# A change to a kernel

A Trainium2 kernel in raw Bass. Each change is traced through the code before it is run; then its result is given, and at the end why.

## The inputs

The reference program's inputs, by name, type and shape:

~~~text
x: float32 [3125, 256]
src: int32 [100000]
dst: int32 [100000]
edge_weight: float32 [100000]
L0_gnn_wq: float32 [256, 256]
L0_gnn_bq: float32 [256]
L0_gnn_wk: float32 [256, 256]
L0_gnn_bk: float32 [256]
L0_gnn_wv: float32 [256, 256]
L0_gnn_bv: float32 [256]
L0_gnn_ws: float32 [256, 256]
L0_gnn_bs: float32 [256]
L0_gnn_we: float32 [1, 1]
L0_gnn_be: float32 [1]
L0_gnn_g1: float32 [256]
L0_gnn_b1: float32 [256]
L0_gnn_g2: float32 [256]
L0_gnn_b2: float32 [256]
L0_gnn_w_ff1: float32 [256, 512]
L0_gnn_b_ff1: float32 [512]
L0_gnn_w_ff2: float32 [512, 256]
L0_gnn_b_ff2: float32 [256]
L0_ffn_router_w: float32 [32, 256]
L0_ffn_router_b: float32 [32]
L0_ffn_W1: float32 [32, 256, 64]
L0_ffn_b1: float32 [32, 64]
L0_ffn_W2: float32 [32, 64, 256]
L0_ffn_b2: float32 [32, 256]
~~~

## The kernel

This version passes the check below. Parts that the changes do not touch are left out, as marked.

~~~python
import concourse.bass as bass
from concourse import mybir
from contextlib import ExitStack
F32 = mybir.dt.float32
BF16 = mybir.dt.bfloat16
I32 = mybir.dt.int32
U32 = mybir.dt.uint32
ALU = mybir.AluOpType
ACT = mybir.ActivationFunctionType
AX = mybir.AxisListType.X
N, D, E = 3125, 256, 100000
FF = 2 * D
NEXP, HID = 32, 64
EPS = 1e-5
RSQRT = float(0x5F3759DF)
NEWTON = 3
P = 128
TILE = 125
NT = N // TILE
KH = D // P
CHUNK = 128
SUB = 2
PC = 8
PP = 98
EROW = PC * CHUNK
NC = PP * PC
SPAN = SUB * CHUNK
PS = PC // SUB
NS = PP * PS
WIN = 5
NW = N // WIN
STEPS = -(-E // SPAN) + NW - 1
GROUP = 2
GC = GROUP * SUB
LOADG = 4
BODY = 2 * LOADG
NG = -(-STEPS // (BODY * GROUP)) * BODY
TURNS = NG // BODY
SLOTS = NG * GROUP
SBLK = SLOTS // P
LO = 128
ROW = NT * LO
DIST = 5
TABW = 2 * CHUNK + 3 * CHUNK // 2
BIG = 1e30
MAGIC = 12582912.0
SHIFT = 30.0
SCALE = float(D) ** -0.5
MT = (N + NEXP * (P - 1)) // P
ZROWS = MT * P // TURNS
XROW = HID + 1
W_ROW = KH * HID + D + 1
SCH = [(c, min(512, ROW - c)) for c in range(0, ROW, 512)]
TRG = [(g, min(4, NT - g)) for g in range(0, NT, 4)]
class Order:
    def __init__(self, eng, sem, per=None):
        self.eng, self.sem, self.per, self.base, self.n = eng, sem, per, 0, 0
    def begin(self, t):
        self.base, self.n = t * self.per, 0
    def end(self):
        assert self.n == self.per, (self.n, self.per)
    def __call__(self, ins, mark=None):
        ins.then_inc(self.sem, 1)
        self.n += 1
        self.eng.wait_ge(self.sem, self.base + self.n)
        if mark is not None:
            self.eng.sem_inc(mark, 1)
def gnn_moe(nc, x, src, dst, edge_weight, wq, bq, wk, bk, wv, bv, ws, bs, we, be, g1, b1, g2, b2,
            w_ff1, b_ff1, w_ff2, b_ff2, router_w, router_b, W1, eb1, W2, eb2, out):
    ctx = ExitStack()
    with ctx:
        def sb(name, shape, dt=F32):
            return ctx.enter_context(nc.sbuf_tensor(name, shape, dt))
        def sem(name):
            return ctx.enter_context(nc.semaphore(name))
        def sem2(name):
            return [sem(name + "0"), sem(name + "1")]
        edge_tab = nc.dram_tensor("edge_tab", [NC, TABW], F32)
        term_rows = nc.dram_tensor("term_rows", [3, SLOTS * SUB, CHUNK], BF16)
        dist_dram = nc.dram_tensor("dist_dram", [DIST, LO], BF16)
        last_lin = nc.dram_tensor("last_lin", [NW], U32)
        adj = nc.dram_tensor("adj", [SLOTS * WIN, ROW], F32)
        xs_dram = nc.dram_tensor("xs_dram", [MT * P, D], F32)
        ys_dram = nc.dram_tensor("ys_dram", [MT * P, D], F32)
        w_dram = nc.dram_tensor("w_dram", [NEXP * P, W_ROW], F32)
        q_dram = nc.dram_tensor("q_dram", [NT, P, KH * TILE], F32)
# ... lines 87 to 94 left out
        before = sb("before", [P, P])
# ... lines 96 to 102 left out
        rw_sb = sb("rw_sb", [P, KH, NEXP])
# ... lines 104 to 112 left out
        row = {k: v[0] for k, v in rows.items()}
        kT = sb("kT", [P, KH, NT, LO])
        V_buf = sb("V", [P, NT * D])
        V = V_buf[0:TILE, :].rearrange("p (t d) -> p t d", d=D)
        x1 = sb("x1", [TILE, NT, D])
        ARENA = 21888
        arena = sb("arena", [P, ARENA])
        at = [0]
        def view(cols, rows_=P):
            at[0] += cols
            assert at[0] <= ARENA, at[0]
            return arena[0:rows_, at[0] - cols:at[0]]
# ... lines 125 to 147 left out
        STAGES = 4
# ... lines 149 to 151 left out
        LOADW = LOADG * GC * CHUNK
# ... lines 153 to 156 left out
        Z = view(2 * ROW).rearrange("p (s c) -> p s c", s=2)
        PT = view(2 * NT * TILE).rearrange("p (s j d) -> p s j d", s=2, j=NT)
        at[0] = 0
        def two(*shape):
            n = 2
            for d in shape:
                n *= d
            v = view(n)
            if len(shape) == 1:
                return v.rearrange("p (s c) -> p s c", s=2)
            return v.rearrange("p (s a c) -> p s a c", s=2, a=shape[0])
        gT, x1T, xfT = two(FF // P, TILE), two(KH, TILE), two(KH, TILE)
        x1c, xf = two(D), two(D)
        x_all = view(NT * D, TILE).rearrange("p (t d) -> p t d", d=D)
        xf_all = x_all
        owner = view(MT * NEXP).rearrange("p (j e) -> p j e", e=NEXP)
        RT = NT * NEXP
        k_flat = kT[:, :, :, :].rearrange("p k j l -> p (k j l)")
        lg, work, hot, total, upto, fresh = (k_flat[:, i * RT:(i + 1) * RT] for i in range(6))
        by_tile = lambda ap: ap.rearrange("p (t e) -> p t e", e=NEXP)
        by_exp = lambda ap: ap.rearrange("p (e t) -> p e t", t=NT)
        ES = 8
        xs, ws_e = (V_buf[:, a:a + ES * n].rearrange("p (s c) -> p s c", s=ES) for a, n in ((0, D), (ES * D, W_ROW + 1)))
        xsT, hid, ys = (view(ES * n).rearrange("p (s c) -> p s c", s=ES) for n in (KH * P, P, D))
# ... lines 181 to 194 left out
        qs = sb("qs", [P, 2, KH, TILE])
        qT = sb("qT", [P, 2, KH, TILE])
        st = sb("st", [TILE, NT, 6])
        st2 = sb("st2", [TILE, NT, 6])
        mean = sb("mean", [TILE, NT])
        var = sb("var", [TILE, NT])
        dif = sb("dif", [TILE, NT])
        rstd = sb("rstd", [TILE, NT])
# ... lines 203 to 209 left out
        yt = sb("yt", [TILE, D])
# ... lines 211 to 220 left out
        bank = [ctx.enter_context(nc.psum_tensor(f"bank{i}", [P, 512], F32)) for i in range(8)]
        XLOADS = 5
# ... lines 223 to 226 left out
        dve_mark, pool_mark = sem("dve_mark"), sem("pool_mark")
        dve_ord, diag_set, rows_bc, dist_set = sem("dve_ord"), sem("diag_set"), sem("rows_bc"), sem("dist_set")
# ... lines 229 to 235 left out
        nodes_in = [sem(f"nodes_in{i}") for i in range(XLOADS)]
        excluded, xb_set = sem("excluded"), sem("xb_set")
# ... lines 238 to 246 left out
         x1_ready) = (sem(n) for n in (
            "gidx_set", "s_ready", "s_used", "nmax_set", "e_ready", "p_ready", "front_ord", "tr_ready", "pt_ready",
            "attn_done", "o_used", "back_ord", "x1_ready"))
        x_in = [sem(f"x_in{i}") for i in range(XLOADS)]
        n1_ord, y2_ord, x1n_set = sem("n1_ord"), sem("y2_ord"), sem("x1n_set")
        (x1c_set, x1T_ps, x1T_set, f1_ps, g_set, f2_ps, y2_used, xf_set, xfc_set, xfT_ps, xfT_set, lg_ps,
         lg_set) = (sem(n) for n in (
            "x1c_set", "x1T_ps", "x1T_set", "f1_ps", "g_set", "f2_ps", "y2_used", "xf_set", "xfc_set", "xfT_ps", "xfT_set",
            "lg_ps", "lg_set"))
        (zeros_set, xs_zeroed, w_made, hot_set, ranks_ps, own_set, pos_set, xs_stored, ones_row, oidx_set, xsT_ps, xsT_set,
         hid_ps, hid_set, o_ps, ys_set, gathered, o_set, out_done) = (sem(n) for n in (
            "zeros_set", "xs_zeroed", "w_made", "hot_set", "ranks_ps", "own_set", "pos_set", "xs_stored", "ones_row", "oidx_set",
            "xsT_ps", "xsT_set", "hid_ps", "hid_set", "o_ps", "ys_set", "gathered", "o_set", "out_done"))
        xs_in, w_in, ys_stored = ([sem(f"{n}{q}") for q in range(ES)] for n in ("xs_in", "w_in", "ys_stored"))
        o_in = [sem(f"o_in{i}") for i in range(XLOADS)]
        NWB = NW // TILE
        NCONST = 7
        x_t = x.rearrange("(t p) d -> p t d", p=TILE)
        xs_v, ys_v = (v.ap().rearrange("(j p) d -> p j d", p=P) for v in (xs_dram, ys_dram))
        out_t = out.rearrange("(t p) d -> p t d", p=TILE)
        adj_v = adj.ap().rearrange("(s d) (h l) -> (d h) s l", d=WIN, l=LO)
        q_v = q_dram.ap().rearrange("t p c -> p t c")
        edge_tab_v = edge_tab.ap().rearrange("(p k) c -> p k c", k=PC)
        def node_tile(v, t):
            return v[:, bass.ds(t, 1), :].rearrange("p t d -> p (t d)")
        KV_FIRST = 3
        def skewed(eng, front, back, pause=None):
            def pair(i):
                front(2 * i + 1, 1, i)
                back(2 * i, 0, i)
                front(2 * i + 2, 0, i + 1)
                back(2 * i + 1, 1, i)
            front(0, 0, 0)
            pair(0)
            begin = 1
            if pause:
                with eng.Fori(begin, KV_FIRST) as i:
                    pair(i)
                begin = KV_FIRST
                pause()
            with eng.Fori(begin, NT // 2) as i:
                pair(i)
            back(NT - 1, 0, NT // 2)
        def pipeline(eng, *stages, n=NT, per=2):
            most = max(lag for _, lag in stages)
            begin = -(-(most + 3) // per)
            end = n // per
            def at_time(i, r):
                for step, lag in stages:
                    c = r - lag
                    if not (isinstance(i, int) and not 0 <= per * i + c < n):
                        step(per * i + c, c % per, i + c // per)
            for t in range(per * begin):
                at_time(t // per, t % per)
            with eng.Fori(begin, end) as i:
                for r in range(per):
                    at_time(i, r)
            for t in range(per * end, n + most):
                at_time(t // per, t % per)
        def staged(norm_, front, back):
            def step(t, s, u, v):
                if not (isinstance(t, int) and t + 1 >= NT):
                    front(t + 1, 1 - s, v)
                if not (isinstance(t, int) and t + 2 >= NT):
                    norm_(t + 2, s, u + 1)
                back(t, s, u)
# ... lines 313 to 318 left out
        def each(eng, step):
            for t in range(3):
                step(t, t % 2, t // 2)
            with eng.Fori(1, NT // 2) as i:
                step(2 * i + 1, 1, i)
                step(2 * i + 2, 0, i + 1)
        def turns(eng, step):
            def turn(i):
                for j in range(BODY):
                    step(i * BODY + j, j, i)
            turn(0)
            with eng.Fori(1, TURNS - 1) as i:
                turn(i)
            turn(TURNS - 1)
        def wait_from(eng, s, value):
            if not (isinstance(value, int) and value <= 0):
                eng.wait_ge(s, value)
        def product_bank(j):
            return bank[j % 2 + 4 * (j % STAGES // 2)]
        def j_bank(first, s):
            return first + s % 2
# ... lines 340 to 360 left out
        def _(sp):
# ... lines 362 to 393 left out
            def load_rows(n, s):
                sp.dma_start(dist_rows[2:DIST, s, :], term_rows.ap().rearrange("c i e -> c (i e)")[
                    :, bass.ds(n * LOADW, LOADW)]).then_inc(rows_in[s], 16)
            sp.wait_ge(terms_stored, 16 * SUB * SBLK)
            sp.wait_ge(tabT_done, SBLK)
# ... lines 399 to 401 left out
            def put(g, j, i):
                if j == 0:
                    sp.dma_start(xs_dram.ap()[bass.ds(i * ZROWS, ZROWS), :], zeros[0:ZROWS, 0:D]).then_inc(xs_zeroed, 16)
                if j % LOADG == 2 and not (isinstance(i, int) and i == TURNS - 1):
                    sp.wait_ge(dist_done, g + 2)
                    load_rows(2 * i + j // LOADG + 2, j // LOADG)
                sp.wait_ge(sums_ready, g + 1)
                sp.dma_start(adj_v[:, bass.ds(g * GROUP, GROUP), :],
                             stage[0:TILE, j % STAGES, :, :]).then_inc(stored[j % STAGES], 16)
            turns(sp, put)
            def load_q(t, s, u):
                wait_from(sp, s_ready, len(SCH) * (t - 1))
                sp.dma_start(qT[:, s, :, :].rearrange("p k t -> p (k t)"),
                             q_v[:, bass.ds(t, 1), :].rearrange("p t c -> p (t c)")).then_inc(q_in[s], 16)
                if isinstance(t, int):
                    for dst_ap, src_ap in w_parts[2 * t:2 * t + 2]:
                        sp.dma_start(dst_ap, src_ap, allow_slow_non_contiguous=True).then_inc(w_made, 16)
# ... lines 419 to 421 left out
            sp.wait_ge(x1_ready, NT)
            for i in range(XLOADS):
                c = slice(i * NT // XLOADS, (i + 1) * NT // XLOADS)
                sp.dma_start(x_all[:, c, :], x_t[:, c, :]).then_inc(x_in[i], 16)
            sp.wait_ge(xs_stored, 16 * NT)
            def load_xs(j, s, u):
                wait_from(sp, xsT_ps, j - ES + 1)
                sp.dma_start(xs[:, s, :], node_tile(xs_v, j)).then_inc(xs_in[s], 16)
            def put_ys(j, s, u):
                sp.wait_ge(ys_set, j + 1)
                sp.dma_start(node_tile(ys_v, j), ys[:, s, :]).then_inc(ys_stored[s], 16)
            pipeline(sp, (load_xs, 0), (put_ys, 6), n=MT, per=ES)
            for i in range(XLOADS):
                c = slice(i * NT // XLOADS, (i + 1) * NT // XLOADS)
                sp.wait_ge(o_set, i + 1)
                sp.dma_start(out_t[:, c, :], x1[:, c, :]).then_inc(out_done, 16)
            sp.wait_ge(out_done, 16 * XLOADS)
        @block.gpsimd
        def _(pool):
            nc.gpsimd.memset(ident[:, :], 0.0).then_inc(pool_ord, 1)
            nc.gpsimd.memset(before[:, :], 1.0).then_inc(pool_ord, 1)
            nc.gpsimd.memset(zeros[:, :], 0.0).then_inc(zeros_set, 1)
            pool.wait_ge(pool_ord, 2)
            nc.gpsimd.affine_select(out=ident[:, :], in_=ident[:, :], compare_op=ALU.not_equal, fill=1.0, base=0,
                                    pattern=[[-1, P]], channel_multiplier=1).then_inc(consts_set, 1)
            nc.gpsimd.memset(ones[:, :], 1.0).then_inc(consts_set, 1)
            nc.gpsimd.iota(iota_c[:, :], [[1, PS], [PS, PP]], base=0, channel_multiplier=0,
                           allow_small_or_imprecise_dtypes=True).then_inc(consts_set, 1)
            nc.gpsimd.iota(iota_row[:, :], [[1, P]], base=0, channel_multiplier=0,
                           allow_small_or_imprecise_dtypes=True).then_inc(consts_set, 1)
            nc.gpsimd.iota(step_col[:, :], [[P, SBLK]], base=0, channel_multiplier=1,
                           allow_small_or_imprecise_dtypes=True).then_inc(consts_set, 1)
            nc.gpsimd.iota(win_col[:, :], [[TILE, NWB]], base=0, channel_multiplier=1,
                           allow_small_or_imprecise_dtypes=True).then_inc(consts_set, 1)
            nc.gpsimd.memset(kT[:, :, :, TILE:LO], 0.0).then_inc(consts_set, 1)
            pool.wait_ge(kv_params_in, 16 * len(first_params))
            pool.wait_ge(consts_set, NCONST)
            for k in range(KH):
                d = ws_sb[:, k, k * P:(k + 1) * P]
                nc.gpsimd.tensor_tensor(d, d, ident[:, :], ALU.add).then_inc(ws_set, 1)
            nc.gpsimd.affine_select(out=before[:, :], in_=before[:, :], compare_op=ALU.is_gt, fill=0.0, base=0,
                                    pattern=[[1, P]], channel_multiplier=-1).then_inc(ws_set, 1)
            pool.wait_ge(idx_set, 1)
            pool.wait_ge(tab_stored, 16)
            for b in range(SBLK):
                for u in range(SUB):
                    nc.gpsimd.indirect_dma_start(
                        gath[:, b, u, :], None, edge_tab.ap()[:, :],
                        bass.IndirectOffsetOnAxis(ap=cidx[:, u, b:b + 1], axis=0)).then_inc(gath_in[b], 16)
            pool.wait_ge(tabT_done, SBLK)
            pool.wait_ge(terms_stored, 16 * SUB * SBLK)
            nc.gpsimd.memset(dist_rows[0:2, :, :], 1.0).then_inc(ones_set, 1)
            pool.wait_ge(arow_set, 1)
            for q in range(STAGES):
                pool.wait_ge(stored[q], 16 * (NG // STAGES))
            def fetch(t, s, u):
                wait_from(pool, p_ready, t - 1)
                nc.gpsimd.tensor_copy(gidx[0:TILE, s:s + 1], arow[0:TILE, bass.ds(t, 1)]).then_inc(gidx_set, 1)
                pool.wait_ge(gidx_set, t + 1)
                pool.sem_inc(pool_mark, 1)
                nc.gpsimd.indirect_dma_start(
                    A_sb[0:TILE, s, :], None, adj.ap()[:, :],
                    bass.IndirectOffsetOnAxis(ap=gidx[0:TILE, s:s + 1], axis=0)).then_inc(a_in[s], 16)
            each(pool, fetch)
            def pick(t, s, u):
                pool.wait_ge(x1n_set, t + 1)
                wait_from(pool, x1T_ps, t - 1)
                pool.sem_inc(pool_mark, 1)
                nc.gpsimd.tensor_copy(x1c[0:TILE, s, :], node_tile(x1, t)).then_inc(x1c_set, 1)
            def offset(t, s, u):
                if isinstance(t, int) and t == 0:
                    for i in range(XLOADS):
                        pool.wait_ge(x_in[i], 16)
                nc.gpsimd.tensor_tensor(node_tile(x_all, t), node_tile(x_all, t), row["b2"][0:TILE, :], ALU.add).then_inc(xb_set, 1)
            pool.wait_ge(params_in, 16 * len(params))
            pipeline(pool, (pick, 0), (offset, 5))
            pool.wait_ge(xs_zeroed, 16 * TURNS)
            pool.wait_ge(pos_set, 1)
            for t in range(NT):
                nc.gpsimd.indirect_dma_start(xs_dram.ap()[:, :], bass.IndirectOffsetOnAxis(ap=pos_i[:, t:t + 1], axis=0),
                                             xf_all[:, t, :], None).then_inc(xs_stored, 16)
            pool.wait_ge(w_made, 16 * len(w_parts))
            pool.wait_ge(own_set, 1)
            def weights(j, s, u):
                wait_from(pool, o_ps, j - ES + 1)
                nc.gpsimd.tensor_copy(oidx[:, s:s + 1], own_row[:, bass.ds(j, 1)]).then_inc(oidx_set, 1)
                pool.wait_ge(oidx_set, j + 1)
                pool.sem_inc(pool_mark, 1)
                nc.gpsimd.indirect_dma_start(ws_e[:, s, 0:W_ROW], None, w_dram.ap()[:, :],
                                             bass.IndirectOffsetOnAxis(ap=oidx[:, s:s + 1], axis=0)).then_inc(w_in[s], 16)
            pipeline(pool, (weights, 0), n=MT, per=ES)
            for s in range(ES):
                pool.wait_ge(ys_stored[s], 16 * (MT // ES))
            for i in range(XLOADS):
                for t in range(i * NT // XLOADS, (i + 1) * NT // XLOADS):
                    nc.gpsimd.indirect_dma_start(xf_all[:, t, :], None, ys_dram.ap()[:, :],
                                                 bass.IndirectOffsetOnAxis(ap=pos_i[:, t:t + 1], axis=0)).then_inc(o_in[i], 16)
        @block.scalar
        def _(act):
# ... lines 521 to 526 left out
            act.wait_ge(kv_params_in, 16 * len(first_params))
            act.wait_ge(consts_set, NCONST)
            nc.scalar.mul(bqs_col[:, :], bq_col[:, :], SCALE).then_inc(q_ready, 1)
            act.wait_ge(stats_set, 1)
            def n_norm(t, s, u):
                wait_from(act, hT_ps, t - 1)
                nc.scalar.activation(h[:, s, :], node_tile(V, t), ACT.Identity, bias=nmr[:, bass.ds(t, 1)],
                                     scale=rstd[:, bass.ds(t, 1)]).then_inc(h_ready, 1)
            def n_front(t, s, u):
                act.wait_ge(hT_ps, t + 1)
                wait_from(act, vs_ps, t - 1)
                nc.scalar.copy(hT[:, s, :, :], bank[2 + s][:, 0:KH * TILE].rearrange("p (k t) -> p k t", k=KH)).then_inc(hT_ready, 1)
# ... lines 539 to 558 left out
            def turn_of_nodes(i):
                step(2 * i, 0, i, i)
                step(2 * i + 1, 1, i, i + 1)
# ... lines 562 to 572 left out
                def steps(tab):
                    return tab[:, b * SUB * P:(b + 1) * SUB * P].rearrange("p (i u) -> p i u", u=SUB)
# ... lines 575 to 577 left out
            def columns(g, j, i):
                s, q = j % 2, j % STAGES
                act.wait_ge(dist_done, g + 1)
                wait_from(act, prod_done, g - STAGES + 1)
                for k in range(GC):
                    i = g * GC + k
                    ins = nc.scalar.activation(Ys[:, q, k, :], bank[2 + s][:, k * LO:(k + 1) * LO], ACT.Relu,
                                               scale=nval_tab[:, bass.ds(i, 1)])
                ins.then_inc(y_ready, 1)
            turns(act, columns)
            def exps(t, s, b):
                c, n = SCH[b]
                ins = nc.scalar.activation(Z[0:TILE, s, c:c + n], Z[0:TILE, s, c:c + n], ACT.Exp, bias=nmax[:, s:s + 1])
                if b == len(SCH) - 1:
                    ins.then_inc(e_ready, 1)
            def weights(t, s, t_next):
                wait_from(act, attn_done, t - 1)
                for g, (j, n) in enumerate(TRG):
                    act.wait_ge(tr_ready, len(TRG) * t + g + 1)
                    nc.scalar.copy(PT[0:TILE, s, j:j + n, :], bank[4 + g % 2][0:TILE, 0:n * TILE].rearrange(
                        "p (n d) -> p n d", n=n)).then_inc(pt_ready, 1)
                    if t_next is not None and g:
                        if g == 1:
                            act.wait_ge(nmax_set, t_next + 1)
                        exps(t_next, 1 - s, g - 1)
                if t_next is not None:
                    exps(t_next, 1 - s, len(SCH) - 1)
# ... lines 605 to 614 left out
            act.wait_ge(params_in, 16 * len(params))
            def f_copy(t, s, u):
                act.wait_ge(x1T_ps, t + 1)
                wait_from(act, f1_ps, t - 1)
                nc.scalar.copy(x1T[:, s, :, :], bank[s][:, 0:KH * TILE].rearrange("p (k t) -> p k t", k=KH)).then_inc(x1T_set, 1)
            def f_gelu(t, s, u):
                act.wait_ge(f1_ps, t + 1)
                wait_from(act, f2_ps, t - 1)
                for m in range(FF // P):
                    ins = nc.scalar.activation(gT[:, s, m, :], bank[2 + s][:, m * TILE:(m + 1) * TILE], ACT.Gelu_apprx_tanh,
                                               bias=bf1_col[:, m:m + 1])
                ins.then_inc(g_set, 1)
            pipeline(act, (f_gelu, 1), (f_copy, 0))
            def r_pick(t, s, u):
                act.wait_ge(xf_set, t + 1)
                wait_from(act, xfT_ps, t - 1)
                nc.scalar.copy(xf[0:TILE, s, :], node_tile(xf_all, t)).then_inc(xfc_set, 1)
            def r_copy(t, s, u):
                act.wait_ge(xfT_ps, t + 1)
                wait_from(act, lg_ps, t - 1)
                nc.scalar.copy(xfT[:, s, :, :], bank[6 + s][:, 0:KH * TILE].rearrange("p (k t) -> p k t", k=KH)).then_inc(xfT_set, 1)
            pipeline(act, (r_pick, 0), (r_copy, 1))
            act.wait_ge(ones_row, 1)
            def e_copy(j, s, u):
                act.wait_ge(xsT_ps, j + 1)
                wait_from(act, hid_ps, j - ES + 1)
                nc.scalar.copy(xsT[:, s, :], bank[j_bank(0, s)][:, 0:KH * P]).then_inc(xsT_set, 1)
            def e_relu(j, s, u):
                act.wait_ge(hid_ps, j + 1)
                wait_from(act, o_ps, j - ES + 1)
                nc.scalar.activation(hid[0:HID, s, :], bank[j_bank(2, s)][0:HID, 0:P], ACT.Relu,
                                     bias=w2s[0:HID, s, D:D + 1]).then_inc(hid_set, 1)
            pipeline(act, (e_relu, 1), (e_copy, 0), n=MT, per=ES)
        @block.vector
        def _(dve):
            V_ = nc.vector
# ... lines 651 to 655 left out
            def rounded(ap, in_ap, mul, add):
                od(V_.tensor_scalar(ap, in_ap, mul, add, ALU.mult, ALU.add))
                od(V_.tensor_scalar_add(ap, ap, MAGIC))
                od(V_.tensor_scalar_add(ap, ap, -MAGIC))
            def statistics(st):
                od(V_.tensor_tensor(mean[:, :], st[:, :, 1], st[:, :, 4], ALU.add))
                od(V_.tensor_scalar_mul(mean[:, :], mean[:, :], 0.5))
                od(V_.tensor_tensor(dif[:, :], st[:, :, 1], st[:, :, 4], ALU.subtract))
                od(V_.tensor_tensor(var[:, :], st[:, :, 2], st[:, :, 5], ALU.add))
                od(V_.scalar_tensor_tensor(dif[:, :], dif[:, :], 0.25, dif[:, :], ALU.mult, ALU.mult))
                od(V_.tensor_scalar(var[:, :], var[:, :], 1.0 / D, EPS, ALU.mult, ALU.add))
                od(V_.tensor_tensor(var[:, :], var[:, :], dif[:, :], ALU.add))
                od(V_.tensor_single_scalar(rstd[:, :].bitcast(I32), var[:, :].bitcast(I32), 1, ALU.logical_shift_right))
                od(V_.tensor_scalar(rstd[:, :].bitcast(I32), rstd[:, :].bitcast(I32), -1.0, RSQRT, ALU.mult, ALU.add))
                for _ in range(NEWTON):
                    od(V_.tensor_tensor(dif[:, :], rstd[:, :], rstd[:, :], ALU.mult))
                    od(V_.tensor_tensor(dif[:, :], dif[:, :], var[:, :], ALU.mult))
                    od(V_.tensor_scalar(dif[:, :], dif[:, :], -0.5, 1.5, ALU.mult, ALU.add))
                    od(V_.tensor_tensor(rstd[:, :], rstd[:, :], dif[:, :], ALU.mult))
            def st_tile(t):
                return st[:, bass.ds(t, 1), :].rearrange("p t c -> p (t c)")
            def st2_tile(t):
                return st2[:, bass.ds(t, 1), :].rearrange("p t c -> p (t c)")
            def normalised(out_ap, in_ap, t):
                return V_.tensor_scalar(out_ap, in_ap, mean[:, bass.ds(t, 1)], rstd[:, bass.ds(t, 1)],
                                        ALU.subtract, ALU.mult)
            for i in range(XLOADS):
                dve.wait_ge(nodes_in[i], 16)
                with dve.Fori(i * NT // XLOADS, (i + 1) * NT // XLOADS) as t:
                    V_.bn_stats(st_tile(t), node_tile(V, t)).then_inc(dve_ord, 1)
            od.n += NT
            dve.wait_ge(dve_ord, od.n)
            statistics(st)
            V_.scalar_tensor_tensor(nmr[:, :], mean[:, :], -1.0, rstd[:, :], ALU.mult, ALU.mult).then_inc(stats_set, 1)
            dve.wait_ge(consts_set, NCONST)
            i1 = iota_row[0:1, :]
            od(V_.tensor_tensor(cmp_o[0:1, 0:P], i1, i1, ALU.mult))
# ... lines 693 to 783 left out
            def one_hot(g, s, k):
                cols = slice(k * SUB, (k + 1) * SUB)
                ins = V_.tensor_tensor(Xs[:, s, cols, :], iota_row[:, 0:TILE].unsqueeze(1).to_broadcast([P, SUB, TILE]),
                                       code_tab[:, bass.ds(g * GC + k * SUB, SUB)].unsqueeze(2).to_broadcast([P, SUB, TILE]),
                                       ALU.is_equal)
                if k == GROUP - 1:
                    ins.then_inc(x_ready, 1)
# ... lines 791 to 817 left out
            def exclude(t, s, u):
                dve.wait_ge(a_in[s], 16 * (u + 1))
                wait_from(dve, tr_ready, len(TRG) * (t - 1))
                V_.tensor_scalar(Z[0:TILE, s, :], A_sb[0:TILE, s, :], 0.0, -BIG, ALU.is_equal, ALU.mult).then_inc(excluded, 1)
# ... lines 822 to 834 left out
            def weigh(t, s, u):
                dve.wait_ge(e_ready, t + 1)
                V_.tensor_tensor_reduce(out=Z[0:TILE, s, :], in0=Z[0:TILE, s, :], in1=A_sb[0:TILE, s, :], scale=1.0,
                                        scalar=0.0, op0=ALU.mult, op1=ALU.add, accum_out=den[:, s:s + 1]).then_inc(p_ready, 1)
# ... lines 839 to 852 left out
                b_ord.end()
            pipeline(dve, (guard, 1), (exclude, 0), (weigh, 1), (back, 2))
            statistics(st)
            n1_o = Order(dve, n1_ord, 2)
            y2_o = Order(dve, y2_ord, 2)
            def x1_norm(t, s, u):
                n1_o.begin(t)
                n1_o(normalised(node_tile(x1, t), node_tile(x1, t), t))
                n1_o(V_.tensor_tensor(node_tile(x1, t), node_tile(x1, t), row["g1"][0:TILE, :], ALU.mult))
                V_.tensor_tensor(node_tile(x1, t), node_tile(x1, t), row["b1"][0:TILE, :], ALU.add).then_inc(x1n_set, 1)
                n1_o.end()
            def y2_sum(t, s, u):
                y2_o.begin(t)
                dve.wait_ge(f2_ps, t + 1)
                dve.wait_ge(x1c_set, t + 1)
                V_.tensor_tensor(yt[:, :], bank[4 + s][0:TILE, 0:D], node_tile(x1, t), ALU.add).then_inc(y2_used, 1)
                dve.wait_ge(y2_used, t + 1)
                y2_o(V_.tensor_tensor(node_tile(x1, t), yt[:, :], row["bf2"][0:TILE, :], ALU.add), dve_mark)
                y2_o(V_.bn_stats(st2_tile(t), node_tile(x1, t)))
                y2_o.end()
            pipeline(dve, (x1_norm, 0), (y2_sum, 4))
            statistics(st2)
            def all_tiles(row_):
                return row_[0:TILE, :].unsqueeze(1).to_broadcast([TILE, NT, D])
            with dve.Fori(0, NT) as t:
                normalised(node_tile(x1, t), node_tile(x1, t), t).then_inc(dve_ord, 1)
            od.n += NT
            dve.wait_ge(dve_ord, od.n)
            od(V_.tensor_tensor(x1[:, :, :], x1[:, :, :], all_tiles(row["g2"]), ALU.mult))
            dve.wait_ge(xb_set, NT)
            od(V_.tensor_tensor(x1[:, :, :], x1[:, :, :], x_all, ALU.add))
            with dve.Fori(0, NT) as t:
                V_.bn_stats(st_tile(t), node_tile(x1, t)).then_inc(dve_ord, 1)
            od.n += NT
            dve.wait_ge(dve_ord, od.n)
            statistics(st)
            od(V_.memset(hid[HID:XROW, :, :], 1.0))
            dve.sem_inc(ones_row, 1)
            def r_norm(t, s, u):
                normalised(node_tile(xf_all, t), node_tile(x1, t), t).then_inc(xf_set, 1)
            def r_logits(t, s, u):
                dve.wait_ge(lg_ps, t + 1)
                V_.tensor_tensor(node_tile(by_tile(lg), t)[0:TILE, :], bank[4 + s][0:TILE, 0:NEXP], row["rb"][0:TILE, :],
                                 ALU.add).then_inc(lg_set, 1)
            pipeline(dve, (r_norm, 0), (r_logits, 4))
            dve.wait_ge(lg_set, NT)
            lg_t, work_t, hot_t = (by_tile(ap)[0:TILE] for ap in (lg, work, hot))
            e_bc = iota_row[0:TILE, 0:NEXP].unsqueeze(1).to_broadcast([TILE, NT, NEXP])
            def over_experts(ap):
                return ap[:, :].unsqueeze(2).to_broadcast([TILE, NT, NEXP])
            FAR = 1024.0
# ... lines 904 to 935 left out
            def e_out(j, s, u):
                dve.wait_ge(o_ps, j + 1)
                wait_from(dve, ys_stored[s], 16 * u)
                V_.tensor_scalar_max(ys[:, s, :], bank[j_bank(4, s)][:, 0:D], 0.0).then_inc(ys_set, 1)
# ... lines 940 to 945 left out
        def _(pe):
# ... lines 947 to 949 left out
            def transposed(src_ap, ps):
                for k in range(KH):
                    ins = tr(ps[:, k * TILE:(k + 1) * TILE], src_ap[:, k * P:(k + 1) * P], ident[0:TILE, 0:TILE])
                return ins
            pe.wait_ge(kv_params_in, 16 * len(first_params))
            pe.wait_ge(ws_set, KH)
            def n_front(t, s, u):
                pe.wait_ge(h_ready, t + 1)
                wait_from(pe, hT_ready, t - 1)
                transposed(h[:, s, :], bank[2 + s]).then_inc(hT_ps, 1)
# ... lines 960 to 974 left out
            def spread():
                pe.wait_ge(diag_set, 1)
                mm(bank[0][:, 0:NS], ones[0:PP, :], s_diag, start=True, stop=True).then_inc(rows_bc, 1)
                pe.wait_ge(diag_set, 2)
                mm(bank[1][:, 0:4 * PP], ones[0:PP, :], s_diag[:, 0:4 * PP], start=True, stop=True).then_inc(rows_bc, 1)
# ... lines 980 to 1001 left out
            def distances(g, s, j, loads):
                if j % LOADG == 0:
                    pe.wait_ge(rows_in[j // LOADG], 16 * loads)
                wait_from(pe, y_ready, g - 1)
                for k in range(GC):
                    c = ((j % LOADG) * GC + k) * CHUNK
                    ins = mm(bank[2 + s][:, k * LO:(k + 1) * LO], dist_rows[:, j // LOADG, c:c + CHUNK], dist_rhs[:, :],
                             start=True, stop=True)
                ins.then_inc(dist_done, 1)
            distances(0, 0, 0, 1)
            distances(1, 1, 1, 1)
            def product(g, j, i):
                s = j % 2
                pe.wait_ge(y_ready, g + 1)
                if not (isinstance(i, int) and i == TURNS - 1 and j >= BODY - 2):
                    distances(g + 2, s, (j + 2) % BODY, i + 1 + (j + 2) // BODY)
                pe.wait_ge(x_ready, g + 1)
                wait_from(pe, sums_ready, g - STAGES + 1)
                for k in range(GC):
                    o = product_bank(j)[0:TILE, k // SUB * LO:(k // SUB + 1) * LO]
                    ins = mm(o, Xs[:, j % STAGES, k, :], Ys[:, j % STAGES, k, :], start=(k % SUB == 0), stop=(k % SUB == SUB - 1))
                ins.then_inc(prod_done, 1)
# ... lines 1024 to 1026 left out
            def front(t, s, u):
                pe.wait_ge(q_in[s], 16 * (u + 1))
                for b, (c, n) in enumerate(SCH):
                    ahead = len(SCH) - 4
                    wait_from(pe, s_used, len(SCH) * t + (b - 3 if b >= 4 else min(b + 1 - ahead, 0)))
                    for k in range(KH):
                        ins = mm(bank[b % 4][0:TILE, 0:n], qT[:, s, k, :],
                                 kT[:, k, c // LO:(c + n) // LO, :].rearrange("p j l -> p (j l)"),
                                 start=(k == 0), stop=(k == KH - 1))
                    ins.then_inc(s_ready, 1)
# ... lines 1037 to 1039 left out
                def weigh(g):
                    j0, n = TRG[g]
                    pe.wait_ge(pt_ready, len(TRG) * t + g + 1)
                    for j in range(j0, j0 + n):
                        ins = mm(bank[6 + s][0:TILE, 0:D], PT[0:TILE, s, j, :], V[:, j, :], start=(j == 0), stop=(j == NT - 1))
                    return ins
# ... lines 1046 to 1058 left out
            pe.wait_ge(params_in, 16 * len(params))
            def f_tr(t, s, u):
                pe.wait_ge(x1c_set, t + 1)
                wait_from(pe, x1T_set, t - 1)
                transposed(x1c[0:TILE, s, :], bank[s]).then_inc(x1T_ps, 1)
            def f_1(t, s, u):
                pe.wait_ge(x1T_set, t + 1)
                wait_from(pe, g_set, t - 1)
                for m in range(FF // P):
                    for k in range(KH):
                        ins = mm(bank[2 + s][:, m * TILE:(m + 1) * TILE], wf1_sb[:, k, m * P:(m + 1) * P], x1T[:, s, k, :],
                                 start=(k == 0), stop=(k == KH - 1))
                ins.then_inc(f1_ps, 1)
            def f_2(t, s, u):
                pe.wait_ge(g_set, t + 1)
                wait_from(pe, y2_used, t - 1)
                for m in range(FF // P):
                    ins = mm(bank[4 + s][0:TILE, 0:D], gT[:, s, m, :], wf2_sb[:, m, :], start=(m == 0), stop=(m == FF // P - 1))
                ins.then_inc(f2_ps, 1)
            pipeline(pe, (f_1, 1), (f_tr, 0), (f_2, 2))
            pe.wait_ge(y2_used, NT)
            def r_tr(t, s, u):
                pe.wait_ge(xfc_set, t + 1)
                wait_from(pe, xfT_set, t - 1)
                transposed(xf[0:TILE, s, :], bank[6 + s]).then_inc(xfT_ps, 1)
            def r_logits(t, s, u):
                pe.wait_ge(xfT_set, t + 1)
                wait_from(pe, lg_set, t - 1)
                for k in range(KH):
                    ins = mm(bank[4 + s][0:TILE, 0:NEXP], xfT[:, s, k, :], rw_sb[:, k, :], start=(k == 0), stop=(k == KH - 1))
                ins.then_inc(lg_ps, 1)
            pipeline(pe, (r_tr, 0), (r_logits, 1))
            pe.wait_ge(hot_set, 1)
            pe.wait_ge(ws_set, KH + 1)
            half = (NT + 1) // 2 * NEXP
# ... lines 1094 to 1099 left out
            def e_tr(j, s, u):
                pe.wait_ge(xs_in[s], 16 * (u + 1))
                wait_from(pe, xsT_set, j - 1)
                for k in range(KH):
                    ins = tr(bank[j_bank(0, s)][:, k * P:(k + 1) * P], xs[:, s, k:D:KH], ident[:, :])
                ins.then_inc(xsT_ps, 1)
            def e_1(j, s, u):
                pe.wait_ge(xsT_set, j + 1)
                pe.wait_ge(w_in[s], 16 * (u + 1))
                wait_from(pe, hid_set, j - 1)
                for k in range(KH):
                    ins = mm(bank[j_bank(2, s)][0:HID, 0:P], w1s[:, s, k * HID:(k + 1) * HID], xsT[:, s, k * P:(k + 1) * P],
                             start=(k == 0), stop=(k == KH - 1))
                ins.then_inc(hid_ps, 1)
            def e_2(j, s, u):
                pe.wait_ge(hid_set, j + 1)
                wait_from(pe, ys_set, j - 1)
                mm(bank[j_bank(4, s)][:, 0:D], hid[0:XROW, s, :], w2s[0:XROW, s, 0:D], start=True, stop=True).then_inc(o_ps, 1)
            pipeline(pe, (e_1, 1), (e_tr, 0), (e_2, 2), n=MT, per=ES)
    return nc
_INS = ['x', 'src', 'dst', 'edge_weight', 'L0_gnn_wq', 'L0_gnn_bq', 'L0_gnn_wk', 'L0_gnn_bk', 'L0_gnn_wv', 'L0_gnn_bv',
# ... lines 1121 to 1123 left out
def kernel(**inputs):
# ... lines 1125 to 1130 left out
    for name in _INS:
        a = _np.ascontiguousarray(inputs[name])
        arrays[f"in_{name}"] = a
        args.append(nc.dram_tensor(f"in_{name}", a.shape, _mybir.dt.from_np(a.dtype), kind="ExternalInput").ap())
    out = nc.dram_tensor("out_0", (3125, 256), _mybir.dt.float32, kind="ExternalOutput").ap()
# ... lines 1136 to 1139 left out
~~~

## The check

Each version is built for the chip and then run in the instruction-level simulator with its race detector on. The run must end, and the outputs must be finite and agree with the reference within bounds. A version can fail by a data race, a semaphore race, a deadlock, NaN or inf, wrong values, a read of memory that it has not written, or a refusal by the build. The simulator fills memory that was never written with NaN and refuses most reads of bytes that still belong to an earlier tile.

## Change 1, to the kernel above

~~~diff
--- before.py
+++ after.py
@@ -195,7 +195,10 @@
         qs = sb("qs", [P, 2, KH, TILE])
         qT = sb("qT", [P, 2, KH, TILE])
         st = sb("st", [TILE, NT, 6])
-        st2 = sb("st2", [TILE, NT, 6])
+        st2, st3 = sb("st2", [TILE, 2, 6]), sb("st3", [TILE, 2, 6])
+        mv2, mv3 = sb("mv2", [TILE, 2, 2]), sb("mv3", [TILE, 2, 2])
+        minus_half = sb("minus_half", [TILE, 1])
+        rs2, rs3 = sb("rs2", [TILE, 2]), sb("rs3", [TILE, 2])
         mean = sb("mean", [TILE, NT])
         var = sb("var", [TILE, NT])
         dif = sb("dif", [TILE, NT])
@@ -247,20 +250,21 @@
          x1_ready) = (sem(n) for n in (
             "gidx_set", "s_ready", "s_used", "nmax_set", "e_ready", "p_ready", "front_ord", "tr_ready", "pt_ready",
             "attn_done", "o_used", "back_ord", "x1_ready"))
-        x_in = [sem(f"x_in{i}") for i in range(XLOADS)]
-        n1_ord, y2_ord, x1n_set = sem("n1_ord"), sem("y2_ord"), sem("x1n_set")
+        n1_ord, n2_ord, x1n_set, x1b_set = sem("n1_ord"), sem("n2_ord"), sem("x1n_set"), sem("x1b_set")
+        st2_set, mv2_set, rs2_set, st3_set, mv3_set, rs3_set = (sem(n) for n in (
+            "st2_set", "mv2_set", "rs2_set", "st3_set", "mv3_set", "rs3_set"))
         (x1c_set, x1T_ps, x1T_set, f1_ps, g_set, f2_ps, y2_used, xf_set, xfc_set, xfT_ps, xfT_set, lg_ps,
          lg_set) = (sem(n) for n in (
             "x1c_set", "x1T_ps", "x1T_set", "f1_ps", "g_set", "f2_ps", "y2_used", "xf_set", "xfc_set", "xfT_ps", "xfT_set",
             "lg_ps", "lg_set"))
         (zeros_set, xs_zeroed, w_made, hot_set, ranks_ps, own_set, pos_set, xs_stored, ones_row, oidx_set, xsT_ps, xsT_set,
-         hid_ps, hid_set, o_ps, ys_set, gathered, o_set, out_done) = (sem(n) for n in (
+         hid_ps, hid_set, o_ps, ys_set, o_set, out_done) = (sem(n) for n in (
             "zeros_set", "xs_zeroed", "w_made", "hot_set", "ranks_ps", "own_set", "pos_set", "xs_stored", "ones_row", "oidx_set",
-            "xsT_ps", "xsT_set", "hid_ps", "hid_set", "o_ps", "ys_set", "gathered", "o_set", "out_done"))
+            "xsT_ps", "xsT_set", "hid_ps", "hid_set", "o_ps", "ys_set", "o_set", "out_done"))
         xs_in, w_in, ys_stored = ([sem(f"{n}{q}") for q in range(ES)] for n in ("xs_in", "w_in", "ys_stored"))
         o_in = [sem(f"o_in{i}") for i in range(XLOADS)]
         NWB = NW // TILE
-        NCONST = 7
+        NCONST = 8
         x_t = x.rearrange("(t p) d -> p t d", p=TILE)
         xs_v, ys_v = (v.ap().rearrange("(j p) d -> p j d", p=P) for v in (xs_dram, ys_dram))
         out_t = out.rearrange("(t p) d -> p t d", p=TILE)
@@ -269,6 +273,7 @@
         edge_tab_v = edge_tab.ap().rearrange("(p k) c -> p k c", k=PC)
         def node_tile(v, t):
             return v[:, bass.ds(t, 1), :].rearrange("p t d -> p (t d)")
+        R_LAG = 8
         KV_FIRST = 3
         def skewed(eng, front, back, pause=None):
             def pair(i):
@@ -422,7 +427,7 @@
             sp.wait_ge(x1_ready, NT)
             for i in range(XLOADS):
                 c = slice(i * NT // XLOADS, (i + 1) * NT // XLOADS)
-                sp.dma_start(x_all[:, c, :], x_t[:, c, :]).then_inc(x_in[i], 16)
+                sp.dma_start(x_all[:, c, :], x_t[:, c, :]).then_inc(nodes_in[i], 16)
             sp.wait_ge(xs_stored, 16 * NT)
             def load_xs(j, s, u):
                 wait_from(sp, xsT_ps, j - ES + 1)
@@ -454,6 +459,7 @@
             nc.gpsimd.iota(win_col[:, :], [[TILE, NWB]], base=0, channel_multiplier=1,
                            allow_small_or_imprecise_dtypes=True).then_inc(consts_set, 1)
             nc.gpsimd.memset(kT[:, :, :, TILE:LO], 0.0).then_inc(consts_set, 1)
+            nc.gpsimd.memset(minus_half[:, :], -0.5).then_inc(consts_set, 1)
             pool.wait_ge(kv_params_in, 16 * len(first_params))
             pool.wait_ge(consts_set, NCONST)
             for k in range(KH):
@@ -488,13 +494,30 @@
                 wait_from(pool, x1T_ps, t - 1)
                 pool.sem_inc(pool_mark, 1)
                 nc.gpsimd.tensor_copy(x1c[0:TILE, s, :], node_tile(x1, t)).then_inc(x1c_set, 1)
-            def offset(t, s, u):
+            def ffn_offset(t, s, u):
+                pool.wait_ge(x1c_set, t + 1)
+                pool.sem_inc(pool_mark, 1)
+                nc.gpsimd.tensor_tensor(node_tile(x1, t), node_tile(x1, t), row["bf2"][0:TILE, :], ALU.add).then_inc(x1b_set, 1)
+            def norm_offset(t, s, u):
                 if isinstance(t, int) and t == 0:
                     for i in range(XLOADS):
-                        pool.wait_ge(x_in[i], 16)
+                        pool.wait_ge(nodes_in[i], 32)
                 nc.gpsimd.tensor_tensor(node_tile(x_all, t), node_tile(x_all, t), row["b2"][0:TILE, :], ALU.add).then_inc(xb_set, 1)
+            def inverse_spread(rs, mv, s, done, t):
+                nc.gpsimd.tensor_scalar_add(rs[:, s:s + 1], mv[:, s, 1:2], EPS).then_inc(done, 1)
+                pool.wait_ge(done, 2 * t + 1)
+                pool.sem_inc(pool_mark, 1)
+                nc.gpsimd.tensor_tensor(rs[:, s:s + 1], rs[:, s:s + 1], minus_half[:, :], ALU.pow).then_inc(done, 1)
+            def spread_2(t, s, u):
+                pool.wait_ge(mv2_set, t + 1)
+                pool.sem_inc(pool_mark, 1)
+                inverse_spread(rs2, mv2, s, rs2_set, t)
+            def spread_3(t, s, u):
+                pool.wait_ge(mv3_set, t + 1)
+                pool.sem_inc(pool_mark, 1)
+                inverse_spread(rs3, mv3, s, rs3_set, t)
             pool.wait_ge(params_in, 16 * len(params))
-            pipeline(pool, (pick, 0), (offset, 5))
+            pipeline(pool, (pick, 0), (ffn_offset, 0), (spread_2, 4), (norm_offset, 4), (spread_3, 5))
             pool.wait_ge(xs_zeroed, 16 * TURNS)
             pool.wait_ge(pos_set, 1)
             for t in range(NT):
@@ -624,7 +647,6 @@
                     ins = nc.scalar.activation(gT[:, s, m, :], bank[2 + s][:, m * TILE:(m + 1) * TILE], ACT.Gelu_apprx_tanh,
                                                bias=bf1_col[:, m:m + 1])
                 ins.then_inc(g_set, 1)
-            pipeline(act, (f_gelu, 1), (f_copy, 0))
             def r_pick(t, s, u):
                 act.wait_ge(xf_set, t + 1)
                 wait_from(act, xfT_ps, t - 1)
@@ -633,7 +655,7 @@
                 act.wait_ge(xfT_ps, t + 1)
                 wait_from(act, lg_ps, t - 1)
                 nc.scalar.copy(xfT[:, s, :, :], bank[6 + s][:, 0:KH * TILE].rearrange("p (k t) -> p k t", k=KH)).then_inc(xfT_set, 1)
-            pipeline(act, (r_pick, 0), (r_copy, 1))
+            pipeline(act, (f_gelu, 1), (f_copy, 0), (r_copy, R_LAG + 1), (r_pick, R_LAG))
             act.wait_ge(ones_row, 1)
             def e_copy(j, s, u):
                 act.wait_ge(xsT_ps, j + 1)
@@ -674,8 +696,6 @@
                     od(V_.tensor_tensor(rstd[:, :], rstd[:, :], dif[:, :], ALU.mult))
             def st_tile(t):
                 return st[:, bass.ds(t, 1), :].rearrange("p t c -> p (t c)")
-            def st2_tile(t):
-                return st2[:, bass.ds(t, 1), :].rearrange("p t c -> p (t c)")
             def normalised(out_ap, in_ap, t):
                 return V_.tensor_scalar(out_ap, in_ap, mean[:, bass.ds(t, 1)], rstd[:, bass.ds(t, 1)],
                                         ALU.subtract, ALU.mult)
@@ -853,48 +873,51 @@
                 b_ord.end()
             pipeline(dve, (guard, 1), (exclude, 0), (weigh, 1), (back, 2))
             statistics(st)
-            n1_o = Order(dve, n1_ord, 2)
-            y2_o = Order(dve, y2_ord, 2)
+            od(V_.memset(hid[HID:XROW, :, :], 1.0))
+            dve.sem_inc(ones_row, 1)
+            n1_o = Order(dve, n1_ord, 1)
+            n2_o = Order(dve, n2_ord, 2)
+            def scaled_and_offset(order, t, mean_, rstd_, scale, offset):
+                v = node_tile(x1, t)
+                order(V_.scalar_tensor_tensor(v, v, mean_, scale, ALU.subtract, ALU.mult))
+                return V_.scalar_tensor_tensor(v, v, rstd_, offset, ALU.mult, ALU.add)
             def x1_norm(t, s, u):
                 n1_o.begin(t)
-                n1_o(normalised(node_tile(x1, t), node_tile(x1, t), t))
-                n1_o(V_.tensor_tensor(node_tile(x1, t), node_tile(x1, t), row["g1"][0:TILE, :], ALU.mult))
-                V_.tensor_tensor(node_tile(x1, t), node_tile(x1, t), row["b1"][0:TILE, :], ALU.add).then_inc(x1n_set, 1)
+                scaled_and_offset(n1_o, t, mean[:, bass.ds(t, 1)], rstd[:, bass.ds(t, 1)], row["g1"][0:TILE, :],
+                                  row["b1"][0:TILE, :]).then_inc(x1n_set, 1)
                 n1_o.end()
             def y2_sum(t, s, u):
-                y2_o.begin(t)
                 dve.wait_ge(f2_ps, t + 1)
-                dve.wait_ge(x1c_set, t + 1)
-                V_.tensor_tensor(yt[:, :], bank[4 + s][0:TILE, 0:D], node_tile(x1, t), ALU.add).then_inc(y2_used, 1)
+                dve.wait_ge(x1b_set, t + 1)
+                V_.tensor_tensor(node_tile(x1, t), bank[4 + s][0:TILE, 0:D], node_tile(x1, t), ALU.add).then_inc(y2_used, 1)
                 dve.wait_ge(y2_used, t + 1)
-                y2_o(V_.tensor_tensor(node_tile(x1, t), yt[:, :], row["bf2"][0:TILE, :], ALU.add), dve_mark)
-                y2_o(V_.bn_stats(st2_tile(t), node_tile(x1, t)))
-                y2_o.end()
-            pipeline(dve, (x1_norm, 0), (y2_sum, 4))
-            statistics(st2)
-            def all_tiles(row_):
-                return row_[0:TILE, :].unsqueeze(1).to_broadcast([TILE, NT, D])
-            with dve.Fori(0, NT) as t:
-                normalised(node_tile(x1, t), node_tile(x1, t), t).then_inc(dve_ord, 1)
-            od.n += NT
-            dve.wait_ge(dve_ord, od.n)
-            od(V_.tensor_tensor(x1[:, :, :], x1[:, :, :], all_tiles(row["g2"]), ALU.mult))
-            dve.wait_ge(xb_set, NT)
-            od(V_.tensor_tensor(x1[:, :, :], x1[:, :, :], x_all, ALU.add))
-            with dve.Fori(0, NT) as t:
-                V_.bn_stats(st_tile(t), node_tile(x1, t)).then_inc(dve_ord, 1)
-            od.n += NT
-            dve.wait_ge(dve_ord, od.n)
-            statistics(st)
-            od(V_.memset(hid[HID:XROW, :, :], 1.0))
-            dve.sem_inc(ones_row, 1)
+                dve.sem_inc(dve_mark, 1)
+                V_.bn_stats(st2[:, s, :], node_tile(x1, t)).then_inc(st2_set, 1)
+            def y2_var(t, s, u):
+                dve.wait_ge(st2_set, t + 1)
+                dve.sem_inc(dve_mark, 1)
+                V_.bn_aggr(mv2[:, s, :], st2[:, s, :]).then_inc(mv2_set, 1)
+            def x2_sum(t, s, u):
+                n2_o.begin(t)
+                dve.wait_ge(rs2_set, 2 * t + 2)
+                dve.wait_ge(xb_set, t + 1)
+                n2_o(scaled_and_offset(n2_o, t, mv2[:, s, 0:1], rs2[:, s:s + 1], row["g2"][0:TILE, :], node_tile(x_all, t)),
+                     dve_mark)
+                V_.bn_stats(st3[:, s, :], node_tile(x1, t)).then_inc(st3_set, 1)
+                n2_o.end()
+            def x2_var(t, s, u):
+                dve.wait_ge(st3_set, t + 1)
+                dve.sem_inc(dve_mark, 1)
+                V_.bn_aggr(mv3[:, s, :], st3[:, s, :]).then_inc(mv3_set, 1)
             def r_norm(t, s, u):
-                normalised(node_tile(xf_all, t), node_tile(x1, t), t).then_inc(xf_set, 1)
+                dve.wait_ge(rs3_set, 2 * t + 2)
+                V_.tensor_scalar(node_tile(xf_all, t), node_tile(x1, t), mv3[:, s, 0:1], rs3[:, s:s + 1],
+                                 ALU.subtract, ALU.mult).then_inc(xf_set, 1)
             def r_logits(t, s, u):
                 dve.wait_ge(lg_ps, t + 1)
-                V_.tensor_tensor(node_tile(by_tile(lg), t)[0:TILE, :], bank[4 + s][0:TILE, 0:NEXP], row["rb"][0:TILE, :],
+                V_.tensor_tensor(node_tile(by_tile(lg), t)[0:TILE, :], bank[6 + s][0:TILE, D:D + NEXP], row["rb"][0:TILE, :],
                                  ALU.add).then_inc(lg_set, 1)
-            pipeline(dve, (r_norm, 0), (r_logits, 4))
+            pipeline(dve, (r_logits, R_LAG + 3), (y2_sum, 4), (x1_norm, 0), (y2_var, 4), (x2_sum, 5), (r_norm, 7), (x2_var, 5))
             dve.wait_ge(lg_set, NT)
             lg_t, work_t, hot_t = (by_tile(ap)[0:TILE] for ap in (lg, work, hot))
             e_bc = iota_row[0:TILE, 0:NEXP].unsqueeze(1).to_broadcast([TILE, NT, NEXP])
@@ -1075,19 +1098,17 @@
                 for m in range(FF // P):
                     ins = mm(bank[4 + s][0:TILE, 0:D], gT[:, s, m, :], wf2_sb[:, m, :], start=(m == 0), stop=(m == FF // P - 1))
                 ins.then_inc(f2_ps, 1)
-            pipeline(pe, (f_1, 1), (f_tr, 0), (f_2, 2))
-            pe.wait_ge(y2_used, NT)
             def r_tr(t, s, u):
                 pe.wait_ge(xfc_set, t + 1)
-                wait_from(pe, xfT_set, t - 1)
+                wait_from(pe, lg_set, t - 1)
                 transposed(xf[0:TILE, s, :], bank[6 + s]).then_inc(xfT_ps, 1)
             def r_logits(t, s, u):
                 pe.wait_ge(xfT_set, t + 1)
-                wait_from(pe, lg_set, t - 1)
                 for k in range(KH):
-                    ins = mm(bank[4 + s][0:TILE, 0:NEXP], xfT[:, s, k, :], rw_sb[:, k, :], start=(k == 0), stop=(k == KH - 1))
+                    ins = mm(bank[6 + s][0:TILE, D:D + NEXP], xfT[:, s, k, :], rw_sb[:, k, :], start=(k == 0), stop=(k == KH - 1))
                 ins.then_inc(lg_ps, 1)
-            pipeline(pe, (r_tr, 0), (r_logits, 1))
+            pipeline(pe, (r_logits, R_LAG + 1), (f_1, 1), (f_tr, 0), (f_2, 2), (r_tr, R_LAG))
+            pe.wait_ge(y2_used, NT)
             pe.wait_ge(hot_set, 1)
             pe.wait_ge(ws_set, KH + 1)
             half = (NT + 1) // 2 * NEXP
~~~

### Trace

1. The diff, in order.
 - Tiles: `st2` shrinks from [125,25,6] to [125,2,6]; `st3`, `mv2`, `mv3`, `rs2`, `rs3`, `minus_half` are added.
 - Semaphores: `x_in`, `y2_ord`, `gathered` go; `n2_ord`, `x1b_set`, `st2_set`, `mv2_set`, `rs2_set`, `st3_set`, `mv3_set`, `rs3_set` come. `NCONST` becomes 8; `R_LAG = 8`.
 - SP: the second load of x increments `nodes_in[i]`.
 - Pool: memset of `minus_half`; `ffn_offset`, `norm_offset`, `spread_2`, `spread_3` join the pipeline.
 - ACT: two pipelines become `(f_gelu, 1), (f_copy, 0), (r_copy, R_LAG + 1), (r_pick, R_LAG)`.
 - DVE: the memset of `hid` moves earlier; whole-array normalisation becomes per-tile stages, with lags 11, 4, 0, 4, 5, 7, 5.
 - PE: two pipelines become `(r_logits, R_LAG + 1), (f_1, 1), (f_tr, 0), (f_2, 2), (r_tr, R_LAG)`; logits move from `bank[4 + s]` to `bank[6 + s]`, columns 256 to 287.

2. Space and constants. The old `st2` took 600 bytes per partition. The new tiles take 48+48+16+16+4+8+8 = 148, so the total falls. Increments of `consts_set` on Pool: `ident`, `ones`, `iota_c`, `iota_row`, `step_col`, `win_col`, `kT`, `minus_half`, which is 8. `NCONST = 8` agrees.

3. `nodes_in`. Does the second use confuse waits? DVE waits for 16 from the first load. SP issues the second load after `sp.wait_ge(x1_ready, NT)`, long after the first landed, and Pool waits for 32, the full sum. This closes.

4. The moved memset. Does `od(V_.memset(hid[HID:XROW, :, :], 1.0))` hit live attention data? By the view sizes, `hid` lies at arena columns 13264 to 14288, which may overlap `PT`. The memset follows all of DVE's `back` stages, whose printed counterpart on PE ends the last product before DVE can use it. The wait inside `back` is partly left out, so this is not closed line by line; nothing printed contradicts it.

5. Pool operands. `minus_half`, `rs2`, `mv2` are SBUF tiles of one column each, and Pool touches no PSUM. The raise to a power is `ALU.pow` on Pool; the Trainium skill does not say whether that op is accepted there. `rs2_set` rises by two per tile, and the wait for 2t+1 precedes the second op, so `rs` is read after it is written.

6. Slots of `mv2`, `rs2`, `st2`. At time T, DVE runs y2_sum(T-4), y2_var(T-4), x2_sum(T-5). For tile 0, y2_var writes `mv2` slot 0 at T=4, x2_sum(0) reads it at T=5 and waits on both of its `scalar_tensor_tensor` ops, and y2_var(2) rewrites it at T=6. Pool's spread_2(2) waits `mv2_set` 3, which comes after that. `st2` slot 0 is rewritten at T=6; x2_sum(0) waited for `rs2_set` 2, which implies bn_aggr(0) finished. These close.

7. Slots of `mv3`, `rs3`, `st3`. At T=7 DVE issues x2_sum(2), r_norm(0), x2_var(2). x2_sum(2) rewrites `st3` slot 0 after waiting `rs2_set` 6; Pool issued spread_3(0), with its wait for `mv3_set` 1, before spread_2(2), so bn_aggr(0) has ended. x2_var(2) rewrites `mv3` slot 0 directly behind r_norm(0), which reads it, with no wait for r_norm(0) to finish. The Trainium skill calls the VectorE queue strict FIFO but warns that its drain is no fence for a read after a write; for a write behind a read it gives no explicit promise. This remains a small possible risk.

8. PSUM bank 6+s. PE's r_tr(t) waits `lg_set` t-1, so DVE has read logits t-2 from the same bank. PE's r_logits(t) waits `xfT_set` t+1, so ACT has read the transposes from it. Each group of two matmuls is issued together, so no other start flag falls inside it. Banks close.

9. Order of the merged stages. `at_time` calls `for step, lag in stages` in list order, and each engine's stream is in order. Take T=9, still in the unrolled head: most = 9, begin = ceil(12/2) = 6, so T runs 0 to 11 there, and T=9 is i=4, r=1.
 - PE: r_logits has c = 1-9 = -8, tile 0; then f_1 tile 8; f_tr tile 9; f_2 tile 7; r_tr tile 1.
 - ACT: f_gelu tile 8; f_copy tile 9; r_copy tile 0; r_pick tile 1.

10. Can PE's r_logits(0) proceed at T=9? Its line is `pe.wait_ge(xfT_set, t + 1)`, value 1. The only increment of `xfT_set` is ACT's `r_copy`, whose first call, tile 0, is the third stage of ACT's T=9. In front of it stands f_gelu(8), with `act.wait_ge(f1_ps, t + 1)`, value 9.

11. What brings `f1_ps` to 9? Only `ins.then_inc(f1_ps, 1)` in `f_1`, once per tile. f_1 for tiles 0 to 7 ran at PE times 1 to 8, giving 8. The ninth comes from f_1(8), the second stage of PE's T=9, behind r_logits(0).

12. Could an earlier time step have run r_copy(0)? At ACT's T=8, r_copy has tile 8-9 = -1 and is skipped; only r_pick(0) runs. Could f_1(8) have run before? At PE's T=8, f_1 has tile 7. Neither escape exists. So PE's r_logits(0) waits on ACT's r_copy(0), which is behind f_gelu(8), which waits on f_1(8), which is behind r_logits(0). The cycle is closed on every schedule.

13. Was there such a cycle before? The passing code ran f_gelu and f_copy to the end before r_pick and r_copy, and PE likewise finished the f stages first; no r stage stood in front of f_1. The merge creates it.

14. Remaining places. DVE and Pool do not break the cycle: neither increments `xfT_set` or `f1_ps`. Their streams run on only until they need products of PE from T=9. The tail at 24 to 35 is never reached.

15. Weighing. The PE–ACT cycle at T=9 is certain from printed lines. Possible earlier stops are a refusal of `ALU.pow` on Pool at build, or a race reported at T=7 for `mv3`; neither is shown by a rule. The forecast is a hang, with PE stopped at `xfT_set` 1 and ACT at `f1_ps` 9.

Verdict before the run: it deadlocks (chance of passing: 4 in 100).

### Result

The version failed with a data race.

~~~text
RaceCondition: Single-core race (core 0)
WRITE(mv3) without proper synchronization with prior op READ(mv3) which is DVE instruction #2928, but this WRITE is only synchronized with DVE instructions through #2927.
Prior Instruction I-4066 : DVE TensorScalarPtr wait:S[rs3_set]>=2 out=[dt.float32@arena_set+3024:[[21888, 125], [1, 256]]] in=[dt.float32@x1_set:[[6400, 125], [1, 256]], dt.float32@mv3_set:[[4, 125], [1, 1]], dt.float32@rs3_set:[[2, 125], [1, 1]]] op0=AluOpType.subtract reverse0=False op1=AluOpType.mult reverse1=False apply_transpose=False is_tensor_scalar_addr=False is_scalar_tensor_tensor=False is_tensor_tensor_scan=False negate_second_output=False  update:S[xf_set]++1
Current Instruction I-4069 : DVE BNStatsAggregate out=[dt.float32@mv3_set:[[4, 125], [1, 2]]] in=[dt.float32@st3_set:[[12, 125], [1, 6]]]  update:S[mv3_set]++1
~~~

## Trying a fix

Step 7 names this fault: DVE #2928 is `r_norm(0)` reading `mv3` slot 0, and I-4069 is `x2_var(2)` rewriting it, synchronized only through #2927. `x2_var` needs `xf_set` at t-1. The cycle of steps 10 to 12 is mended too, by placing PE's `r_logits` behind `f_tr`.

~~~diff
--- before.py
+++ after.py
@@ -908,4 +908,5 @@
             def x2_var(t, s, u):
                 dve.wait_ge(st3_set, t + 1)
+                wait_from(dve, xf_set, t - 1)
                 dve.sem_inc(dve_mark, 1)
                 V_.bn_aggr(mv3[:, s, :], st3[:, s, :]).then_inc(mv3_set, 1)
@@ -1108,5 +1109,5 @@
                     ins = mm(bank[6 + s][0:TILE, D:D + NEXP], xfT[:, s, k, :], rw_sb[:, k, :], start=(k == 0), stop=(k == KH - 1))
                 ins.then_inc(lg_ps, 1)
-            pipeline(pe, (r_logits, R_LAG + 1), (f_1, 1), (f_tr, 0), (f_2, 2), (r_tr, R_LAG))
+            pipeline(pe, (f_1, 1), (f_tr, 0), (f_2, 2), (r_logits, R_LAG + 1), (r_tr, R_LAG))
             pe.wait_ge(y2_used, NT)
             pe.wait_ge(hot_set, 1)
~~~

`r_norm(t - 2)` stands just before `x2_var(t)`, so `xf_set` reaches t-1 without a cycle; the later `mv3_set` increment also protects `rs3`. At T=9 PE now issues `f_1(8)` and `f_tr(9)` before waiting for `xfT_set`, freeing ACT to reach `r_copy(0)`. The remaining waits look back to work already issued. The risk is a later fault that the early stop hid, in left-out lines or numerical bounds; it is modest. Chance of passing: 86 in 100.

The patched version passed the check.

The run confirms that the two patched lines together pass; it tested neither alone, nor was the patched version run on a chip. The patch cures the race and gives up DVE's overlap of `r_norm(t - 2)` with `x2_var(t)`. The forecast's "already issued" is too wide: PE's `r_tr(1)` waits for `r_pick(1)` in ACT's same time step, which closes no cycle because `r_copy(0)` needs `r_tr(0)` from T=8.

## Why change 1 failed

The deciding rule comes from the message: a compute instruction's write must be ordered by a wait or an explicit drain after an earlier compute instruction's read of the same bytes, on one engine too. Before the change `mean` and `rstd` held all tiles, and a wait stood between their reads and the next `statistics`: the one in `n1_o` for the reads of `x1_norm`, and `dve.wait_ge(dve_ord, od.n)` for the loop that normalised `x1` again.

The second fault breaks another rule: waits between in-order engines must not form a cycle.

Harm on a chip from the race is unclear. The Trainium skill says VectorE is strict FIFO, yet that an instruction that is not held can start before the previous one finishes. The stale data that it measures between two VectorE instructions comes from reads after writes, not from writes after reads.

The trace in hindsight. Step 7 found the reported pair, "directly behind r_norm(0), which reads it, with no wait", then called it "a small possible risk", and step 15 ranked it below the hang. It left open that FIFO issue might be enough. The printed code argues otherwise: `od` and `Order` wait between dependent DVE ops, and the `st3_set` increment precedes r_norm(0). T=7 also comes before T=9.

Step 7 names `rs3` but never tests it: spread_3(2) rewrites slot 0 after `mv3_set` 3, which x2_var(2) raises behind r_norm(0) in DVE's order. The new wait makes that order explicit.

The cycle of steps 9 to 12 follows from the code, but no run showed the hang.

Step 14's tail of 24 to 35 is DVE's, where most is 11; with most = 9 on PE and ACT, n + most = 34 and T there runs 24 to 33. Step 5 is loose: of its three tiles only `minus_half` has one column, while `rs2` and `mv2` are used through slices of one column.

To carry over. When whole-array stages become per-tile stages with two slots, check for each slot that compute instructions read and rewrite, unless an explicit drain stands between reader and writer on one engine, that a wait before its rewrite counts, directly or through a chain of waits, the last reader on each engine that reads it, or a later compute instruction or explicit drain there, even where reader and writer share one engine, and rank the faults by the time step at which each is met.
